# A change to a kernel

A Trainium2 kernel in raw Bass. Each change is traced through the code before it is run; then its result is given, and at the end why.

## The inputs

The reference program's inputs, by name, type and shape:

~~~text
x: float32 [2, 128, 256]
ctx_1024: float32 [2, 2048, 128]
mask_BxS2_bf1: bool [2, 2048]
L0_xattn_Wq: float32 [256, 2048]
L0_xattn_Wk: float32 [128, 1024]
L0_xattn_Wv: float32 [128, 1024]
L0_xattn_Wo: float32 [2048, 256]
L0_attn_W_in: float32 [256, 512]
L0_attn_conv_w: float32 [256, 256, 4]
L0_attn_conv_b: float32 [256]
L0_attn_W_x: float32 [256, 160]
L0_attn_W_dt: float32 [128, 256]
L0_attn_b_dt: float32 [256]
L0_attn_A_log: float32 [256, 16]
L0_attn_D: float32 [256]
L0_attn_W_out: float32 [256, 256]
L0_ffn_w1: float32 [1024, 256]
L0_ffn_w2: float32 [256, 1024]
L1_xattn_Wq: float32 [256, 256]
L1_xattn_bq: float32 [256]
L1_xattn_Wk: float32 [128, 256]
L1_xattn_bk: float32 [256]
L1_xattn_Wv: float32 [128, 256]
L1_xattn_bv: float32 [256]
L1_xattn_Wkv_dca: float32 [128, 512]
L1_xattn_bkv_dca: float32 [512]
L1_xattn_qn_w: float32 [16]
L1_xattn_qn_b: float32 [16]
L1_xattn_kn_w: float32 [16]
L1_xattn_kn_b: float32 [16]
L1_xattn_kn_dca_w: float32 [16]
L1_xattn_kn_dca_b: float32 [16]
L1_xattn_Wo: float32 [256, 256]
L1_xattn_bo: float32 [256]
L1_attn_qkv: float32 [256, 768]
L1_attn_o_proj: float32 [256, 256]
L1_attn_gamma: float32 [256]
L1_attn_beta: float32 [256]
L1_ffn_gate_W_packed: int32 [2048, 128]
L1_ffn_gate_scales: float32 [2048, 8]
L1_ffn_up_W_packed: int32 [2048, 128]
L1_ffn_up_scales: float32 [2048, 8]
L1_ffn_down_W_packed: int32 [256, 1024]
L1_ffn_down_scales: float32 [256, 64]
L2_xattn_Wq: float32 [256, 2048]
L2_xattn_Wk: float32 [128, 1024]
L2_xattn_Wv: float32 [128, 1024]
L2_xattn_Wo: float32 [2048, 256]
L2_attn_q_w: float32 [256, 256]
L2_attn_q_b: float32 [256]
L2_attn_k_w: float32 [256, 256]
L2_attn_k_b: float32 [256]
L2_attn_v_w: float32 [256, 256]
L2_attn_v_b: float32 [256]
L2_attn_o_w: float32 [256, 256]
L2_attn_o_b: float32 [256]
L2_attn_q_norm_gamma: float32 [16]
L2_attn_q_norm_beta: float32 [16]
L2_attn_k_norm_gamma: float32 [16]
L2_attn_k_norm_beta: float32 [16]
L2_ffn_norm_w: float32 [256]
L2_ffn_router_w: float32 [32, 256]
L2_ffn_w1: float32 [32, 256, 256]
L2_ffn_w2: float32 [32, 128, 256]
L2_ffn_sg: float32 [256, 256]
L2_ffn_su: float32 [256, 256]
L2_ffn_sd: float32 [256, 256]
L3_xattn_Wq: float32 [256, 2048]
L3_xattn_Wk: float32 [128, 1024]
L3_xattn_Wv: float32 [128, 1024]
L3_xattn_Wo: float32 [2048, 256]
L3_attn_in_proj_w: float32 [1288, 256]
L3_attn_out_proj_w: float32 [256, 512]
L3_attn_D: float32 [8]
L3_attn_dt_bias: float32 [8]
L3_attn_A_log: float32 [8]
L3_attn_bnorm_w: float32 [128]
L3_attn_cnorm_w: float32 [128]
L3_attn_ln_w: float32 [256]
L3_attn_ln_b: float32 [256]
L3_ffn_gate_w: float32 [8, 256]
L3_ffn_w13: float32 [8, 512, 256]
L3_ffn_w2: float32 [8, 256, 256]
L3_ffn_sw1: float32 [256, 256]
L3_ffn_sw2: float32 [256, 256]
L3_ffn_sw3: float32 [256, 256]
L3_ffn_expert_bias: float32 [8]
~~~

## The kernel

This version passes the check below. Parts that the changes do not touch are left out, as marked.

~~~python
from collections import namedtuple
from contextlib import ExitStack
import numpy as np
import concourse.bass as bass
from concourse import mybir
from concourse.alu_op_type import AluOpType as ALU
ACT = mybir.ActivationFunctionType
AX_X = mybir.AxisListType.X
F32 = mybir.dt.float32
BF16 = mybir.dt.bfloat16
F16 = mybir.dt.float16
I32 = mybir.dt.int32
U8 = mybir.dt.uint8
P = 128
B = 2
D = 256
DC = D // P
T = B * P
CTX = 2048
# ... lines 20 to 25 left out
PARTS = ((0, 0), (0, 1), (1, 0))
SEMS = (33, 65)
def semaphores(nc, stack, prefix, names, numbers=None):
    names = names.split()
    assert numbers is None or len(names) <= len(numbers), (prefix, len(names))
    return namedtuple("Semaphores", names)(*[
        stack.enter_context(nc.semaphore(f"{prefix}_{n}", numbers[i] if numbers else None))
        for i, n in enumerate(names)])
# ... lines 34 to 45 left out
    def sb(name, shape, dt=F32):
        return stack.enter_context(nc.sbuf_tensor(name, shape, dt))
    k.x = sb("x", [P, B, D])
    k.xn = sb("xn", [P, B, D])
    k.xnT = sb("xnT", [P, DC, T])
    k.ident = sb("ident", [P, P])
# ... lines 52 to 55 left out
    k.zero = sb("zero", [P, 1])
    k.causal = sb("causal", [P, P])
    k.upper = sb("upper", [P, P])
    k.hm = sb("hm", [P, 16])
# ... lines 60 to 66 left out
    k.ctxT = sb("ctxT", [P, 2, B, CTX], F16)
    k.arena = [sb(f"arena{i}", [P, ARENA]) for i in range(2)]
    k.ps = stack.enter_context(nc.psum_tensor("ps", [P, 8, 512], F32))
# ... lines 70 to 76 left out
    free = [i for i in range(256) if nc.free_contains(i)]
# ... lines 78 to 85 left out
        last = k.nc.vector.bn_stats(k.stats[:, b, :], x[:, b, :])
    chain(last)
    for b in range(B):
        last = k.nc.vector.bn_aggr(k.mv[:, b, :], k.stats[:, b, :])
# ... lines 90 to 92 left out
    chain = Chain(dve, g.dve_chain, k.dve_n)
# ... lines 94 to 98 left out
        last = nc.vector.tensor_scalar(out[:, b, :], x[:, b, :], k.mv[:, b, 0:1], k.rstd[:, 0, b:b + 1],
                                       ALU.subtract, ALU.mult)
# ... lines 101 to 107 left out
    chain = Chain(dve, g.dve_chain, k.dve_n)
# ... lines 109 to 114 left out
    for out, which in ((twice, 1), (once, 0)):
# ... lines 116 to 126 left out
def keep_busy(k, bank, count, data=None):
    for _ in range(count):
        k.nc.tensor.matmul(k.ps[:, bank, :], k.identh[:], k.ctxT[:, 0, 0, 0:512] if data is None else data,
                           start=True, stop=True)
def xT_tensor(k, pe, src, bank, n, cols=None):
    pe.wait_ge(k.g.xn_ready, n + 1)
    for c in range(DC):
        for b in range(B):
            part = src[:, b, c * P:(c + 1) * P] if cols is None else src[:, b, c:D:DC]
            last = k.nc.tensor.transpose(k.ps[:, bank, c * T + b * P:c * T + (b + 1) * P], part, k.ident[:])
    last.then_inc(k.g.xnT_psum, 1)
# ... lines 138 to 142 left out
    at = 0
# ... lines 144 to 146 left out
        dst = k.arena[slot][:, at:at + n]
# ... lines 148 to 169 left out
    at, out = 0, []
# ... lines 171 to 176 left out
def flat(ap):
    return ap.rearrange("p a b -> p (a b)")
# ... lines 179 to 184 left out
QUP, PUP = 64.0, 1024.0
# ... lines 186 to 202 left out
    ps = k.ps
# ... lines 204 to 209 left out
        def sb(nm, shape, dt=F32):
            return stack.enter_context(nc.sbuf_tensor(f"{name}_{nm}", shape, dt))
# ... lines 212 to 215 left out
        bias = sb("bias", [P, B, CTX], BF16)
# ... lines 217 to 241 left out
        s_read = (s.s_read0, s.s_read1)
# ... lines 243 to 360 left out
                def turn_last(part):
                    done = (s.p_high, s.p_low)[part]
                    for half in range(2):
                        pe.wait_ge(done, 2 * XH * B - 1 + half)
                        for t in range(KT // 2):
                            at = (half * KT // 2 + t) * P
                            last = nc.tensor.transpose(TURNED[2 * part + half][:, t, :],
                                                       pp[:, 1, part, at:at + P], k.identh[:])
                        last.then_inc(s.last_psum, 1)
# ... lines 370 to 678 left out
    nc, g, ps, n = k.nc, k.g, k.ps, k.ln
# ... lines 680 to 686 left out
        def sb(nm, shape, dt=F32):
            return stack.enter_context(nc.sbuf_tensor(f"{name}_{nm}", shape, dt))
# ... lines 689 to 708 left out
        sel = k.arena[slot][0:COPIES, own + 3 * NHALF * T:own + 3 * NHALF * T + MN * P].bitcast(BF16)\
# ... lines 710 to 959 left out
    nc, g, ps, n = k.nc, k.g, k.ps, k.ln
# ... lines 961 to 964 left out
        def sb(nm, shape, dt=F32):
            return stack.enter_context(nc.sbuf_tensor(f"{name}_{nm}", shape, dt))
# ... lines 967 to 976 left out
        back = sb("back", [P, 2, B])
# ... lines 978 to 1088 left out
    nc, g, ps, n = k.nc, k.g, k.ps, k.ln
# ... lines 1090 to 1092 left out
        def sb(nm, shape, dt=F32):
            return stack.enter_context(nc.sbuf_tensor(f"{name}_{nm}", shape, dt))
# ... lines 1095 to 1211 left out
    nc, g, ps, n = k.nc, k.g, k.ps, k.ln
# ... lines 1213 to 1222 left out
        def sb(nm, shape, dt=F32):
            return stack.enter_context(nc.sbuf_tensor(f"{name}_{nm}", shape, dt))
# ... lines 1225 to 1228 left out
        sel = sb("sel", [8, P])
# ... lines 1230 to 1324 left out
                def products(first, end):
                    for q in range(first, end):
                        dve.wait_ge(s.gelu_ready, q + 1)
                        nc.vector.scalar_tensor_tensor(inter[:, q, :], ps[:, BANKS[q % RING], T:], FP4_UNIT,
                                                       gelu[:, q % RING, :], ALU.mult, ALU.mult)\
                            .then_inc(s.inter_ready, 1)
# ... lines 1331 to 1351 left out
NH, HW = 16, 16
H_EPS = 1e-6
HS = 0.25
def over_heads(v, heads=NH):
    return v.rearrange("p (a d) -> p a d", a=1).broadcast_to([P, heads, HW])
def per_head(v):
    return v.rearrange("p (h a) -> p h a", a=1).broadcast_to([v.shape[0], v.shape[1], HW])
def heads_layer(k, name, slot, loaded, stage_loads):
    nc, g, ps, n = k.nc, k.g, k.ps, k.ln
    wq, wk, wv, wo, cols, bq, bk, bv, bo = pieces(k, slot, (DC * D,) * 4 + (4,) + (D,) * 4)
    wq, wk, wv, wo = (c3(w, DC) for w in (wq, wk, wv, wo))
    GROUPS = B * NH // 4
    with ExitStack() as stack:
        def sb(nm, shape, dt=F32):
            return stack.enter_context(nc.sbuf_tensor(f"{name}_{nm}", shape, dt))
# ... lines 1367 to 1371 left out
        st = sb("st", [P, B, 2, 2 * NH])
# ... lines 1373 to 1381 left out
        with nc.Block() as block:
# ... lines 1383 to 1413 left out
                def scores(u):
                    b, c, half = u // 4, u // 2 % 2, u % 2
                    pe.wait_ge(s.qT_ready, b + 1)
                    pe.wait_ge(s.km_ready, 2 * b + half + 1)
                    if u >= 2:
                        pe.wait_ge(s.p_cent, u - 1)
                    nc.tensor.matmul(ps[:, 6 + u % 2, :], qT[:, b, c, :],
                                     km[:, b, c, 4 * half:4 * half + 4, :].rearrange("p h t -> p (h t)"),
                                     start=True, stop=True).then_inc(s.s_psum, 1)
# ... lines 1423 to 1501 left out
            def _(dve):
# ... lines 1503 to 1525 left out
                for b in range(B):
                    var = st[:, b, 1, :]
# ... lines 1528 to 1568 left out
def moe_layer(k, name, slot, loaded, stage_loads):
    nc, g, ps, n = k.nc, k.g, k.ps, k.ln
# ... lines 1571 to 1573 left out
    with ExitStack() as stack:
        def sb(nm, shape, dt=F32):
            return stack.enter_context(nc.sbuf_tensor(f"{name}_{nm}", shape, dt))
# ... lines 1577 to 1606 left out
        with nc.Block() as block:
# ... lines 1608 to 1663 left out
            def _(act):
                def w_high(e):
# ... lines 1666 to 1719 left out
            def _(dve):
# ... lines 1721 to 1724 left out
                def w_low(e):
# ... lines 1726 to 1773 left out
                def wide(v):
                    return v.rearrange("p (b a) -> p b a", a=1).broadcast_to(full)
# ... lines 1776 to 1811 left out
LAST = 16
# ... lines 1813 to 1818 stand in the diff
QS_AT = 2304
# ... lines 1820 to 1823 left out
def fine_xattn_layer(k, name, slot, loaded, stage_loads):
    nc, g, ps, n = k.nc, k.g, k.ps, k.ln
    wq, wkv, wdca, wo, cols, bq, bkv, bdca, bo, qnw, qnb, knw, knb = pieces(
        k, slot, (DC * D, 2 * D, 2 * D, DC * D, 2, D, 2 * D, 2 * D, D, D, D, D, D))
    wq, wo = c3(wq, DC), c3(wo, DC)
    GROUPS = B * KT // FGR
    wkv_h, bkv_h = (w.rearrange("p (h e) -> p h e", h=NH) for w in (wkv, bkv))
    v = k.arena[slot][:, V_AT:V_AT + B * KT * VW].rearrange("p (t n) -> p t n", t=B * KT)
    v_heads = v[:, :, 0:NH * (HW + 1)].rearrange("p t (h e) -> p t h e", h=NH)
    other = k.arena[1 - slot]
# ... lines 1834 to 1843 stand in the diff
        ks0 = other[:, KS_AT:].bitcast(F16).rearrange("p (t a y) -> p t a y", t=KT, a=8)
        ks1 = sb("ks1", [P, KT, 8, P], F16)
# ... lines 1846 to 1850 left out
        wdp = pslot[0][:, 512:1024].bitcast(F16).rearrange("p (a n) -> p a n", a=2)
        bhigh = pslot[0][0:2, 1024:1280].bitcast(F16)
        brow = pslot[0][0:2, 1280:1536].bitcast(F16)
        bmask = pslot[0][0:2, 1536:2048]
# ... lines 1855 to 1857 left out
        kstack = pslot[2].bitcast(F16).rearrange("p (u t h a d) -> p u t h a d", u=2, t=FGR, h=NH, a=4)
        late = ks1[:, KT // 2:, :, :].rearrange("p t a y -> p (t a y)").bitcast(F32)
# ... lines 1860 to 1869 stand in the diff
        o = k.xn
# ... lines 1871 to 1882 stand in the diff
        mm = sb("mm", [P, 4])
        mh = sb("mh", [P, 8], F16)
# ... lines 1885 to 1888 left out
        S_BANK = (4, 5, 6)
        ST_BANK = (0, 1, 2)
        O_BANK = (7, 3)
        turned = (s.turned0, s.turned1)
# ... lines 1893 to 1896 left out
        with nc.Block() as block:
            @block.sync
            def _(sp):
                stage_loads(sp)
                for gi in range(GROUPS):
                    tile = FGR * gi
                    if gi == GROUPS * 3 // 4:
                        sp.wait_ge(s.q_turned, 16)
                        sp.wait_ge(s.qT_psum, 1)
                        sp.wait_ge(s.dT_psum, 1)
                        sp.wait_ge(s.vrep_psum, 1)
                    sp.wait_ge(s.k_low, gi + 1)
# ... lines 1909 to 1915 stand in the diff
                                               qstack.rearrange("p n a d -> p (n a d)")).then_inc(s.q_turned, 16)
            @block.gpsimd
# ... lines 1918 to 1924 stand in the diff
                    nc.gpsimd.memset(kstack[:, :, :, j::4, 2, j:8:4].rearrange("p u t h d -> p (u t) h d"), -M_UNIT)
                nc.gpsimd.memset(kstack[:, :, :, :, 2, 8:10].rearrange("p u t h d -> p (u t h) d"), 1.0)
                done(nc.gpsimd.memset(gone[:], 0.0))
                done(nc.gpsimd.affine_select(out=gone[:], in_=gone[:], compare_op=ALU.is_ge, fill=-AWAY, base=P - LAST - 1,
# ... lines 1929 to 1937 stand in the diff
                    return w.rearrange("p (a n) -> p a n", a=1).broadcast_to([P, B, D])
                qr = q.rearrange("p b h d -> p b (h d)")
                for gi in range(GROUPS):
# ... lines 1941 to 1948 left out
                    nc.gpsimd.tensor_tensor(mine[:, :, 1, :], knf[:, gi % 2, :, :, :].rearrange("p t h d -> p (t h) d"),
                                            high, ALU.subtract).then_inc(s.k_low, 1)
# ... lines 1951 to 1971 stand in the diff
                def products(gi):
                    if gi >= 2:
                        pe.wait_ge(s.kn_ready, gi - 1)
                        pe.wait_ge(s.v_ready, gi - 1)
                    for t in range(FGR):
                        tile = FGR * gi + t
                        for a, (cp, wpart) in enumerate(PARTS):
                            nc.tensor.matmul(ps[:, 2 * (gi % 2) + t, :],
                                             k.ctxT[:, cp, tile // KT, tile % KT * P:(tile % KT + 1) * P],
                                             wp[:, wpart, :], start=(a == 0), stop=False)
                def offsets(gi):
# ... lines 1983 to 1995 stand in the diff
                def maxima_turned(G):
# ... lines 1997 to 2002 stand in the diff
# ... lines 2003 to 2047 left out
                pe.wait_ge(s.b_ready, 1)
                pe.wait_ge(s.set, 1)
                offsets(0)
# ... lines 2051 to 2065 stand in the diff
                            for c in range(DC):
# ... lines 2067 to 2079 stand in the diff
                            for b in range(B):
                                last = nc.tensor.transpose(ps[:, 4, c * T + b * P:c * T + (b + 1) * P],
# ... lines 2082 to 2103 stand in the diff
                        for b in range(B):
                            for c in range(DC):
                                at = DC * b + c
# ... lines 2107 to 2134 stand in the diff
                pe.wait_ge(s.v_ready, GROUPS)
# ... lines 2136 to 2142 stand in the diff
                        turn_out(3, 0, (0, 1), O_BANK[(G + 1) % 2])
                    if at == 3 and G + 1 < SETS:
# ... lines 2145 to 2151 stand in the diff
                    if step:
# ... lines 2153 to 2168 left out
            def _(act):
# ... lines 2170 to 2176 left out
                for gi in range(GROUPS):
# ... lines 2178 to 2180 left out
                    nc.scalar.activation(sqt[:, gi % 2, :, :, :], banks(gi)[:, :, :, 0:HW], ACT.Square,
                                         bias=k.zero[:]).then_inc(s.sq_ready, 1)
# ... lines 2183 to 2189 stand in the diff
                        ln_scalar(k, act, n)
                    else:
# ... lines 2192 to 2224 stand in the diff
                    for j in (32, 96):
                        nc.scalar.copy(qs[j:j + 8, b, a:a + 2, :],
                                       ps[j:j + 8, O_BANK[G % 2], 0:P].rearrange("p (a q) -> p a q", a=1)
                                       .broadcast_to([8, 2, P])).then_inc(s.m_set, 1)
# ... lines 2229 to 2247 left out
                for step in range(STEPS):
                    G, at = step // 4, step % 4
                    if step >= 3:
# ... lines 2251 to 2256 stand in the diff
                            copy_out(0, 0, (0, 1), O_BANK[(G + 1) % 2])
# ... lines 2258 to 2264 left out
            def _(dve):
# ... lines 2266 to 2274 left out
                nc.vector.tensor_scalar(wp[:, 0, :], wkv, QUP, None, ALU.mult).then_inc(s.w_high, 1)
                dve.wait_ge(s.w_high, 1)
# ... lines 2277 to 2286 stand in the diff
                    dve.wait_ge(s.sq_ready, gi + 1)
                    nc.vector.tensor_reduce(kst[:, gi % 2, :], sqt[:, gi % 2, :, :, :]
                                            .rearrange("p t h d -> p (t h) d"), AX_X, ALU.add).then_inc(s.var_ready, 1)
                def scale(gi):
# ... lines 2291 to 2294 left out
                    for t in range(FGR):
                        last = nc.vector.tensor_tensor(knf[:, gi % 2, t, :, :], banks(gi)[:, t, :, 0:HW],
                                                       per_head(kst[:, gi % 2, t * NH:(t + 1) * NH]), ALU.mult)
# ... lines 2298 to 2306 stand in the diff
                        ln_vector(k, dve, k.x, k.xn, LN_EPS, n)
                        chain.n = k.dve_n
                    elif gi == 1:
                        nc.vector.tensor_scalar(wdp[:, 0, :], wdca, QUP, None, ALU.mult).then_inc(s.w_high, 1)
# ... lines 2311 to 2352 stand in the diff
                        nc.vector.tensor_copy(qstack[:, :, 2, 8], qb[:]).then_inc(s.aux_ready, 1)
# ... lines 2354 to 2364 stand in the diff
                                at = b * D + c * P
                                last = nc.vector.tensor_tensor(vdb[:, b, c, :, :],
# ... lines 2367 to 2391 stand in the diff
                def maximum(G):
                    dve.wait_ge(s.s_read, 16 * G + 16)
# ... lines 2394 to 2399 left out
                def gather(G, bank):
# ... lines 2401 to 2406 left out
                    nc.vector.tensor_tensor(mine, part[:].rearrange("p j d -> p (j d)"), mine, ALU.add)\
# ... lines 2408 to 2431 stand in the diff
                gather(SETS - 1, 5)
# ... lines 2433 to 2439 left out
def ssd_layer(k, name, slot, loaded, stage_loads):
    nc, g, ps, n = k.nc, k.g, k.ps, k.ln
# ... lines 2442 to 2445 left out
    with ExitStack() as stack:
        def sb(nm, shape, dt=F32):
            return stack.enter_context(nc.sbuf_tensor(f"{name}_{nm}", shape, dt))
# ... lines 2449 to 2463 left out
        A = sb("A", [P, SH])
# ... lines 2465 to 2690 left out
    at = SPARE + (e - 1 if e < 4 else e - 4) * WE // 2
# ... lines 2692 to 2721 left out
    chain = Chain(dve, g.dve_chain, k.dve_n)
    for j in range(PIECES // 2, PIECES):
        dve.wait_ge(g.w_added, PIECES // 2 * (e // 4) + j - PIECES // 2 + 1)
        last = nc.vector.tensor_tensor(y[j], y[j], r[j], ALU.subtract)
# ... lines 2726 to 2732 left out
    chain = Chain(pool, g.pool_chain, k.pool_n)
# ... lines 2734 to 2765 left out
    k.turned = k.arena[own][:, TURNED:TURNED + FE * WE // 2].bitcast(BF16).rearrange("p (e j q) -> p e j q", e=FE, q=P)
# ... lines 2767 to 2769 left out
def fp8_layer(k, name, slot, loaded, stage_loads):
    nc, g, ps, n = k.nc, k.g, k.ps, k.ln
# ... lines 2772 to 2774 left out
    with ExitStack() as stack:
        def sb(nm, shape, dt=F32):
            return stack.enter_context(nc.sbuf_tensor(f"{name}_{nm}", shape, dt))
# ... lines 2778 to 2951 left out
                def wide(v, shape):
                    return v.rearrange("p (b a) -> p b a", a=1).broadcast_to(shape)
# ... lines 2954 to 3048 left out
    at = ARENA - 2 * B * CTX + b * CTX
# ... lines 3050 to 3101 left out
        k.stack = stack
# ... lines 3103 to 3119 left out
        for at, (build, name, _) in enumerate(plan):
# ... lines 3121 to 3181 left out
    cols = [np.tile(L("L1_xattn_" + w), 8).reshape(P, 1) for w in ("kn_dca_w", "kn_dca_b")]
# ... lines 3183 to 3202 left out
~~~

## The check

Each version is built for the chip and then run in the instruction-level simulator with its race detector on. The run must end, and the outputs must be finite and agree with the reference within bounds. A version can fail by a data race, a semaphore race, a deadlock, NaN or inf, wrong values, a read of memory that it has not written, or a refusal by the build. The simulator fills memory that was never written with NaN and refuses most reads of bytes that still belong to an earlier tile.

## Change 1, to the kernel above

~~~diff
--- before.py
+++ after.py
@@ -1813,6 +1813,7 @@
 FGR = 2
 SETS = 8
 STEPS = 4 * SETS
+EARLY = 11
 AHEAD = 5
 VW = 288
 V_AT = 4612
@@ -1834,10 +1835,10 @@
     with ExitStack() as stack:
         def sb(nm, shape, dt=F32):
             return stack.enter_context(nc.sbuf_tensor(f"{name}_{nm}", shape, dt))
-        s = semaphores(nc, stack, name, "wc_ready b_high b_masked b_ready w_high w_low pool_done set "
+        s = semaphores(nc, stack, name, "wc_ready b_split b_ready w_high w_low pool_done set "
                  "kv_psum sq_ready v_ready var_ready std_ready kn_ready k_high k_low turned0 turned1 q_turned "
-                 "q_psum q_added qvar qstd qn_ready q1_ready q2_ready q_high q_stacked aux_ready qT_psum qT_ready "
-                 "d_psum d_added dvar dstd dn_ready dT_psum dT_ready dm_ready vrep_psum vb_ready ds_psum dcent dexp dp_ready "
+                 "q_psum q_added q_centred q_squared qvar qstd qn_ready q1_ready q2_ready q_high q_stacked aux_ready qT_psum qT_ready "
+                 "d_psum d_centred d_squared dvar dstd dn_ready dT_psum dT_ready dm_ready vrep_psum vb_ready ds_psum dcent dexp dp_ready "
                  "dpT_psum dpT_ready do_psum do_ready "
                  "s_ready s_read m_ready m_psum m_set st_ready p_ready mixed o_copied o_psum o_ready oT_psum oT_ready out_psum",
                  k.turns[slot])
@@ -1860,10 +1861,10 @@
         q = late[:, 0:512].rearrange("p (b h d) -> p b h d", b=B, h=NH)
         qsq = late[:, 512:1024].rearrange("p (n d) -> p n d", d=HW)
         q2 = late[:, 1024:1536].rearrange("p (n d) -> p n d", d=HW)
-        kvd = late[0:LAST, 1536:2560].rearrange("p (b j h d) -> p b j h d", b=B, j=2, h=NH)
+        kvd = late[0:B * LAST, 1536:2048].rearrange("p (j h d) -> p j h d", j=2, h=NH)
         qstack = late[:, 2560:3584].bitcast(F16).rearrange("p (n a d) -> p n a d", a=4, d=HW)
         kdm = wkv.rearrange("p (a h y) -> p a h y", a=B * DC, h=8)
-        dsq = wdca[0:LAST, :].rearrange("p (b h d) -> p b h d", b=B, h=NH)
+        dsq = wdca[0:B * LAST, 0:D].rearrange("p (h d) -> p h d", h=NH)
         vdb = flat(wq).rearrange("p (b c h d) -> p b c h d", b=B, c=DC, h=8)
         pd = flat(k.xn[:]).rearrange("p (n y) -> p n y", y=LAST)
         pdT = flat(k.xnT[:]).rearrange("p (b c q) -> p b c q", b=B, c=DC)
@@ -1871,12 +1872,12 @@
         qst = sb("qst", [P, 2, B * NH])
         qb = sb("qb", [P, B * NH])
         kst = sb("kst", [P, 2, FGR * NH])
-        dst = sb("dst", [LAST, 2, B, NH])
-        sel = sb("sel", [LAST, P])
-        kdT = sb("kdT", [P, B * DC, LAST])
+        dst = sb("dst", [B * LAST, 2, NH])
+        sel = sb("sel", [B * LAST, B, P])
+        kdT = sb("kdT", [P, DC, B, LAST])
         dmx = sb("dmx", [P, 2 * NH])
         onesh = sb("onesh", [2, P], F16)
-        eps = sb("eps", [P, 1])
+        eps = sb("eps", [P, 2])
         gone = sb("gone", [P, NH], F16)
         wm = sb("wm", [P, 2, NH])
         mx = sb("mx", [P, 2, 4, 4])
@@ -1909,7 +1910,7 @@
                     sp.dma_start_transpose(
                         ks[tile // KT][:, tile % KT:tile % KT + FGR, :, :].rearrange("p t a y -> p (t a) y"),
                         kstack[:, gi % 2, :, :, :, :].rearrange("p t h a d -> p (t h a d)")).then_inc(turned[gi % 2], 16)
-                    if gi == 10:
+                    if gi == 7:
                         sp.wait_ge(s.q_stacked, 1)
                         sp.wait_ge(s.aux_ready, 2)
                         sp.dma_start_transpose(qs.rearrange("p b a q -> p (b a) q"),
@@ -1918,7 +1919,8 @@
             def _(pool):
                 done = Chain(pool, s.pool_done, 0)
                 nc.gpsimd.memset(onesh[:], 1.0).then_inc(s.set, 1)
-                nc.gpsimd.memset(eps[:], H_EPS * QUP * QUP).then_inc(s.set, 1)
+                nc.gpsimd.memset(eps[:, 0:1], H_EPS * QUP * QUP)
+                nc.gpsimd.memset(eps[:, 1:2], H_EPS).then_inc(s.set, 1)
                 pool.wait_ge(s.b_ready, 1)
                 done(nc.gpsimd.memset(kstack[:, :, :, :, 2, :].rearrange("p u t h d -> p (u t h) d"), 0.0))
                 for j in range(4):
@@ -1929,9 +1931,11 @@
                                              pattern=[[0, NH]], channel_multiplier=-1))
                 done(nc.gpsimd.memset(qstack[:, :, 2, :], 0.0))
                 nc.gpsimd.memset(qstack[:, :, 2, 10:11], AWAY).then_inc(s.set, 1)
-                nc.gpsimd.tensor_copy(sel[:].rearrange("p (h y) -> p h y", h=8),
-                                      k.ident[0:LAST, 0:LAST].rearrange("p (a y) -> p a y", a=1)
-                                      .broadcast_to([LAST, 8, LAST])).then_inc(s.set, 1)
+                for b in range(B):
+                    last = nc.gpsimd.tensor_copy(sel[:, b, :].rearrange("p (h y) -> p h y", h=8),
+                                                 k.ident[0:B * LAST, b * LAST:(b + 1) * LAST]
+                                                 .rearrange("p (a y) -> p a y", a=1).broadcast_to([B * LAST, 8, LAST]))
+                last.then_inc(s.set, 1)
                 nc.gpsimd.memset(v_heads[:, :, :, HW:], 1.0)
                 nc.gpsimd.memset(v[:, :, NH * (HW + 1):], 0.0)
                 def row_of(w):
@@ -1951,21 +1955,22 @@
                     if gi == 4:
                         pool.wait_ge(s.qn_ready, 1)
                         done(nc.gpsimd.tensor_tensor(qr, qr, row_of(qnw), ALU.mult))
+                        nc.gpsimd.tensor_tensor(qr, qr, row_of(qnb), ALU.add).then_inc(s.q1_ready, 1)
                     if gi == 5:
-                        nc.gpsimd.tensor_tensor(qr, qr, row_of(qnb), ALU.add).then_inc(s.q1_ready, 1)
                         pool.wait_ge(s.q1_ready, 1)
-                    if gi == 6:
                         nc.gpsimd.tensor_tensor(q2.rearrange("p (b h) d -> p b (h d)", b=B), qr, row_of(knw), ALU.mult)\
                             .then_inc(s.q2_ready, 1)
                         nc.gpsimd.tensor_tensor(qsq.rearrange("p (b h) d -> p b (h d)", b=B), qr, row_of(knb), ALU.mult)\
                             .then_inc(s.q2_ready, 1)
-                    if gi == 8:
+                    if gi == 6:
                         pool.wait_ge(s.q_high, 1)
                         nc.gpsimd.tensor_copy(qstack[:, :, 1, :], qstack[:, :, 0, :])
                         nc.gpsimd.tensor_tensor(qstack[:, :, 3, :], q2, qstack[:, :, 0, :], ALU.subtract)\
                             .then_inc(s.q_stacked, 1)
-            def s_banks(e):
-                return [(2 * e + which, S_BANK[(2 * e + which) % 3]) for which in range(2)]
+            def s_task(task):
+                quarter, pair, which = task // 4, task // 2 % 2, task % 2
+                G, at = quarter // 4, quarter % 4
+                return G, at, pair, which, S_BANK[task % 3]
             @block.tensor
             def _(pe):
                 wait_weights(k, pe, slot, loaded)
@@ -1983,13 +1988,13 @@
                     for t in range(FGR):
                         last = nc.tensor.matmul(ps[:, 2 * (gi % 2) + t, :], onesh[:], brow, start=False, stop=True)
                     last.then_inc(s.kv_psum, 1)
-                def scores(quarter, pair):
-                    G, at = quarter // 4, quarter % 4
-                    b, a = G // 4, 2 * (G % 4) + pair
-                    for task, bank in s_banks(2 * quarter + pair):
-                        if task >= 3:
-                            pe.wait_ge(s.s_read, task - 2)
-                    for which, (task, bank) in enumerate(s_banks(2 * quarter + pair)):
+                def scores(first, end):
+                    for task in range(first, end):
+                        G, at, pair, which, bank = s_task(task)
+                        b, a = G // 4, 2 * (G % 4) + pair
+                        ahead = task + 1 if which == 0 and task + 1 < end else task
+                        if ahead >= 3:
+                            pe.wait_ge(s.s_read, ahead - 2)
                         nc.tensor.matmul(ps[:, bank, :], qs[half(which), b, a, :],
                                          ks[b][half(which), 4 * at:4 * at + 4, a, :],
                                          start=True, stop=True).then_inc(s.s_ready, 1)
@@ -1997,6 +2002,8 @@
                     pe.wait_ge(s.m_ready, G + 1)
                     if G >= 2:
                         pe.wait_ge(s.o_ready, G - 1)
+                    if G == 1:
+                        pe.wait_ge(s.do_ready, 1)
                     if G == 5:
                         pe.wait_ge(s.oT_ready, 1)
                     for j in (32, 96):
@@ -2051,15 +2058,16 @@
                 offsets(1)
                 keep_busy(k, 7, 5)
                 for gi in range(GROUPS):
-                    if gi == 8:
-                        pe.wait_ge(s.d_added, 1)
-                    if gi < 12:
-                        keep_busy(k, 5 if gi < 3 else 4 if gi < 8 else 6, 3)
-                    if gi + 2 < GROUPS:
-                        products(gi + 2)
-                        offsets(gi + 2)
-                    if gi == 0:
-                        xT_tensor(k, pe, k.xn, 4, n)
+                    if gi == EARLY:
+                        pe.wait_ge(s.q_turned, 16)
+                        for p in range(2):
+                            pe.wait_ge(turned[p], 16 * GROUPS // 4)
+                    if gi >= EARLY:
+                        scores(3 * (gi - EARLY), 3 * (gi - EARLY) + 3)
+                    elif gi >= 8:
+                        keep_busy(k, 6, 3)
+                    else:
+                        keep_busy(k, 4 if gi else 6, 3)
                     if gi == 1:
                         pe.wait_ge(g.xnT_ready, k.xt + 1)
                         for b in range(B):
@@ -2067,13 +2075,29 @@
                                 last = nc.tensor.matmul(ps[:, 7, b * D:(b + 1) * D], k.xnT[:, c, b * P:(b + 1) * P],
                                                         wq[:, c, :], start=(c == 0), stop=(c == DC - 1))
                         last.then_inc(s.q_psum, 1)
+                    if gi + 2 < GROUPS:
+                        products(gi + 2)
+                        offsets(gi + 2)
+                    if gi == 0:
+                        xT_tensor(k, pe, k.xn, 4, n)
                     if gi == 2:
                         pe.wait_ge(s.w_low, 2)
+                        for a, (cp, wpart) in enumerate(PARTS):
+                            last = nc.tensor.matmul(ps[0:B * LAST, 5, :], k.ctxT[:, cp, :, CTX - LAST:],
+                                                    wdp[:, wpart, :], start=(a == 0), stop=(a == len(PARTS) - 1))
+                        last.then_inc(s.d_psum, 1)
+                    if gi == 6:
+                        pe.wait_ge(s.dn_ready, 1)
+                        for c in range(DC):
+                            last = nc.tensor.transpose(ps[:, 5, c * B * LAST:(c + 1) * B * LAST],
+                                                       kvd[:, 0, 8 * c:8 * c + 8, :].rearrange("p h d -> p (h d)"),
+                                                       k.ident[0:B * LAST, 0:B * LAST])
+                        last.then_inc(s.dT_psum, 1)
+                        pe.wait_ge(s.set, 4)
                         for b in range(B):
-                            for a, (cp, wpart) in enumerate(PARTS):
-                                last = nc.tensor.matmul(ps[0:LAST, 5 + b, :], k.ctxT[:, cp, b, CTX - LAST:],
-                                                        wdp[:, wpart, :], start=(a == 0), stop=(a == len(PARTS) - 1))
-                        last.then_inc(s.d_psum, 1)
+                            last = nc.tensor.matmul(ps[:, 7, b * D:(b + 1) * D], sel[:, b, :],
+                                                    kvd[:, 1, :, :].rearrange("p h d -> p (h d)"), start=True, stop=True)
+                        last.then_inc(s.vrep_psum, 1)
                     if gi == 7:
                         pe.wait_ge(s.q1_ready, 1)
                         for c in range(DC):
@@ -2082,22 +2106,7 @@
                                                            q[:, b, 8 * c:8 * c + 8, :].rearrange("p h d -> p (h d)"),
                                                            k.ident[:])
                         last.then_inc(s.qT_psum, 1)
-                    if gi == 10:
-                        pe.wait_ge(s.dn_ready, 1)
-                        for b in range(B):
-                            for c in range(DC):
-                                at = (DC * b + c) * LAST
-                                last = nc.tensor.transpose(ps[:, 5, at:at + LAST],
-                                                           kvd[:, b, 0, 8 * c:8 * c + 8, :]
-                                                           .rearrange("p h d -> p (h d)"), k.ident[0:LAST, 0:LAST])
-                        last.then_inc(s.dT_psum, 1)
-                        pe.wait_ge(s.set, 4)
-                        for b in range(B):
-                            last = nc.tensor.matmul(ps[:, 7, b * D:(b + 1) * D], sel[:],
-                                                    kvd[:, b, 1, :, :].rearrange("p h d -> p (h d)"),
-                                                    start=True, stop=True)
-                        last.then_inc(s.vrep_psum, 1)
-                    if gi == 12:
+                    if gi == 9:
                         pe.wait_ge(s.dm_ready, 1)
                         pe.wait_ge(s.qT_ready, 1)
                         pe.wait_ge(s.vb_ready, 1)
@@ -2107,28 +2116,23 @@
                                 last = nc.tensor.matmul(ps[:, 7, at * P:(at + 1) * P], qT[:, c, b * P:(b + 1) * P],
                                                         kdm[:, at, :, :].rearrange("p h y -> p (h y)"), start=True, stop=True)
                         last.then_inc(s.ds_psum, 1)
-                    if gi == 12:
-                        pe.wait_ge(s.q_turned, 16)
-                        for p in range(2):
-                            pe.wait_ge(turned[p], 16 * GROUPS // 4)
-                    if gi >= 12:
-                        scores(gi - 12, 0)
-                        scores(gi - 12, 1)
-                pe.wait_ge(s.dp_ready, 1)
-                for at in range(B * DC):
-                    last = nc.tensor.transpose(ps[:, 7, at * P:(at + 1) * P],
-                                               pd[:, 8 * at:8 * at + 8, :].rearrange("p h y -> p (h y)"), k.ident[:])
-                last.then_inc(s.dpT_psum, 1)
-                pe.wait_ge(s.dpT_ready, 1)
-                for b in range(B):
-                    for c in range(DC):
-                        last = nc.tensor.matmul(ps[:, 7, b * D + c * P:b * D + (c + 1) * P], pdT[:, b, c, :],
-                                                vdb[:, b, c, :, :].rearrange("p h d -> p (h d)"), start=True, stop=True)
-                last.then_inc(s.do_psum, 1)
-                scores(4, 0)
-                pe.wait_ge(s.do_ready, 1)
+                def turn_last():
+                    pe.wait_ge(s.dp_ready, 1)
+                    for at in range(B * DC):
+                        last = nc.tensor.transpose(ps[:, 3, at * P:(at + 1) * P],
+                                                   pd[:, 8 * at:8 * at + 8, :].rearrange("p h y -> p (h y)"), k.ident[:])
+                    last.then_inc(s.dpT_psum, 1)
+                def mix_last():
+                    pe.wait_ge(s.dpT_ready, 1)
+                    for b in range(B):
+                        for c in range(DC):
+                            last = nc.tensor.matmul(ps[:, 3, b * D + c * P:b * D + (c + 1) * P], pdT[:, b, c, :],
+                                                    vdb[:, b, c, :, :].rearrange("p h d -> p (h d)"), start=True, stop=True)
+                    last.then_inc(s.do_psum, 1)
+                scores(15, 18)
+                pe.wait_ge(s.dcent, 1)
                 maxima_turned(0)
-                scores(4, 1)
+                scores(18, 20)
                 for p in range(2):
                     pe.wait_ge(turned[p], 16 * GROUPS // 2)
                 pe.wait_ge(s.kn_ready, GROUPS)
@@ -2136,7 +2140,11 @@
                 for step in range(STEPS):
                     G, at = step // 4, step % 4
                     if step + AHEAD < STEPS:
-                        scores(step + AHEAD, 0)
+                        scores(4 * (step + AHEAD), 4 * (step + AHEAD) + 2)
+                    if step == 1:
+                        turn_last()
+                    if step == 2:
+                        mix_last()
                     if at == 1 and G >= 1:
                         turn_mixed(G - 1, O_BANK[(G + 1) % 2])
                     if at == 2 and G == 4:
@@ -2145,7 +2153,7 @@
                         maxima_turned(G + 1)
                     scores_turned(step, 0)
                     if step + AHEAD < STEPS:
-                        scores(step + AHEAD, 1)
+                        scores(4 * (step + AHEAD) + 2, 4 * (step + AHEAD) + 4)
                     if step:
                         mix(step - 1, 0)
                     scores_turned(step, 1)
@@ -2183,7 +2191,7 @@
                     nc.scalar.mul(v_heads[:, FGR * gi:FGR * gi + FGR, :, 0:HW], banks(gi)[:, :, :, HW:], 1.0 / QUP)\
                         .then_inc(s.v_ready, 1)
                     act.wait_ge(s.var_ready, gi + 1)
-                    nc.scalar.activation(kst[:, gi % 2, :], kst[:, gi % 2, :], ACT.Sqrt, bias=eps[:],
+                    nc.scalar.activation(kst[:, gi % 2, :], kst[:, gi % 2, :], ACT.Sqrt, bias=eps[:, 0:1],
                                          scale=1.0 / HW)\
                         .then_inc(s.std_ready, 1)
                     if gi == 0:
@@ -2192,33 +2200,42 @@
                         keys_high(gi - 1)
                     if gi == 1:
                         xT_scalar(k, act, k.xnT, 4)
+                    if gi == 2:
+                        act.wait_ge(s.q_centred, 1)
+                        nc.scalar.activation(qsq, q.rearrange("p b h d -> p (b h) d"), ACT.Square, bias=k.zero[:])\
+                            .then_inc(s.q_squared, 1)
+                    if gi == 3:
+                        act.wait_ge(s.qvar, 1)
+                        nc.scalar.activation(qst[:, 1, :], qst[:, 1, :], ACT.Sqrt, bias=eps[:, 1:2], scale=1.0 / HW)\
+                            .then_inc(s.qstd, 1)
+                        act.wait_ge(s.d_centred, 1)
+                        nc.scalar.activation(dsq, kvd[:, 0, :, :], ACT.Square, bias=k.zero[0:B * LAST, :])\
+                            .then_inc(s.d_squared, 1)
                     if gi == 4:
-                        act.wait_ge(s.qvar, 1)
-                        nc.scalar.activation(qst[:, 1, :], qst[:, 1, :], ACT.Sqrt, bias=k.zero[:]).then_inc(s.qstd, 1)
-                    if gi == 7:
+                        act.wait_ge(s.dvar, 1)
+                        nc.scalar.activation(dst[:, 1, :], dst[:, 1, :], ACT.Sqrt, bias=eps[0:B * LAST, 1:2], scale=1.0 / HW)\
+                            .then_inc(s.dstd, 1)
+                    if gi == 6:
                         act.wait_ge(s.q2_ready, 1)
                         act.wait_ge(s.set, 3)
                         nc.scalar.copy(qstack[:, :, 0, :], q2).then_inc(s.q_high, 1)
+                    if gi == 7:
+                        act.wait_ge(s.dT_psum, 1)
+                        nc.scalar.activation(kdT[:].rearrange("p c b y -> p (c b y)"), ps[:, 5, 0:B * DC * LAST], ACT.Identity,
+                                             bias=cols[:, 1:2], scale=cols[:, 0:1]).then_inc(s.dT_ready, 1)
                     if gi == 8:
                         act.wait_ge(s.qT_psum, 1)
                         act.wait_ge(s.b_ready, 1)
                         nc.scalar.copy(flat(qT), ps[:, 4, :]).then_inc(s.qT_ready, 1)
-                    if gi == 9:
-                        act.wait_ge(s.dvar, 1)
-                        nc.scalar.activation(dst[:, 1, :, :], dst[:, 1, :, :], ACT.Sqrt, bias=k.zero[0:LAST, :])\
-                            .then_inc(s.dstd, 1)
-                    if gi == 11:
-                        act.wait_ge(s.dT_psum, 1)
-                        nc.scalar.activation(flat(kdT[:]), ps[:, 5, 0:B * DC * LAST], ACT.Identity,
-                                             bias=cols[:, 1:2], scale=cols[:, 0:1]).then_inc(s.dT_ready, 1)
-                    if gi == 14:
-                        act.wait_ge(s.dcent, 1)
-                        nc.scalar.activation(pd, pd, ACT.Exp, bias=k.zero[:], scale=HS).then_inc(s.dexp, 1)
                 keys_high(GROUPS - 1)
-                act.wait_ge(s.dpT_psum, 1)
-                nc.scalar.copy(pdT.rearrange("p b c q -> p (b c q)"), ps[:, 7, :]).then_inc(s.dpT_ready, 1)
-                act.wait_ge(s.do_psum, 1)
-                nc.scalar.copy(flat(o[:]), ps[:, 7, :]).then_inc(s.do_ready, 1)
+                act.wait_ge(s.dcent, 1)
+                nc.scalar.activation(pd, pd, ACT.Exp, bias=k.zero[:], scale=HS).then_inc(s.dexp, 1)
+                def last_turned():
+                    act.wait_ge(s.dpT_psum, 1)
+                    nc.scalar.copy(pdT.rearrange("p b c q -> p (b c q)"), ps[:, 3, :]).then_inc(s.dpT_ready, 1)
+                def last_mixed():
+                    act.wait_ge(s.do_psum, 1)
+                    nc.scalar.copy(flat(o[:]), ps[:, 3, :]).then_inc(s.do_ready, 1)
                 def set_maxima(G):
                     b, a = G // 4, 2 * (G % 4)
                     act.wait_ge(s.m_psum, G + 1)
@@ -2251,6 +2268,10 @@
                         act.wait_ge(s.mixed, step - 2)
                     for j in range(4):
                         probs(step, j)
+                        if step == 1 and j == 1:
+                            last_turned()
+                        if step == 2 and j == 1:
+                            last_mixed()
                         if at == 3 and j == 1 and G + 1 < SETS:
                             set_maxima(G + 1)
                         if at == 2 and j == 1 and G == 4:
@@ -2277,10 +2298,10 @@
                 nc.vector.scalar_tensor_tensor(wp[:, 1, :], wkv, QUP, wp[:, 0, :], ALU.mult, ALU.subtract)\
                     .then_inc(s.w_low, 1)
                 centre(1, bkv_h)
-                nc.vector.tensor_scalar(bhigh, bkv[0:2, :], QUP, None, ALU.mult).then_inc(s.b_high, 1)
-                dve.wait_ge(s.b_high, 1)
-                nc.vector.tensor_scalar(bmask, bhigh, k.ident[0:2, 1:2], None, ALU.mult).then_inc(s.b_masked, 1)
-                dve.wait_ge(s.b_masked, 1)
+                nc.vector.tensor_scalar(bhigh, bkv[0:2, :], QUP, None, ALU.mult).then_inc(s.b_split, 1)
+                dve.wait_ge(s.b_split, 1)
+                nc.vector.tensor_scalar(bmask, bhigh, k.ident[0:2, 1:2], None, ALU.mult).then_inc(s.b_split, 1)
+                dve.wait_ge(s.b_split, 2)
                 nc.vector.scalar_tensor_tensor(brow, bkv[0:2, :], QUP, bmask, ALU.mult, ALU.subtract)\
                     .then_inc(s.b_ready, 1)
                 def variance(gi):
@@ -2298,9 +2319,7 @@
                     last.then_inc(s.kn_ready, 1)
                 qf = q.rearrange("p b h d -> p (b h) d")
                 mean, var = qst[:, 0, :], qst[:, 1, :]
-                kd = kvd[:, :, 0, :, :]
-                def wide(st):
-                    return st.rearrange("p b (h a) -> p b h a", a=1).broadcast_to([LAST, B, NH, HW])
+                kd = kvd[:, 0, :, :]
                 def beside(gi):
                     if gi == 0:
                         k.dve_n = chain.n
@@ -2311,42 +2330,34 @@
                         dve.wait_ge(s.w_high, 2)
                         nc.vector.scalar_tensor_tensor(wdp[:, 1, :], wdca, QUP, wdp[:, 0, :], ALU.mult, ALU.subtract)\
                             .then_inc(s.w_low, 1)
+                    elif gi == 2:
                         dve.wait_ge(s.q_psum, 1)
-                        for b in range(B):
-                            last = nc.vector.tensor_tensor(q[:, b, :, :].rearrange("p h d -> p (h d)"),
-                                                           ps[:, 7, b * D:(b + 1) * D], bq, ALU.add)
-                        last.then_inc(s.q_added, 1)
-                    elif gi == 2:
-                        dve.wait_ge(s.q_added, 1)
+                        chain(nc.vector.tensor_tensor(q.rearrange("p b h d -> p b (h d)"),
+                                                      ps[:, 7, :].rearrange("p (b n) -> p b n", b=B),
+                                                      bq.rearrange("p (a n) -> p a n", a=1).broadcast_to([P, B, D]), ALU.add))
                         chain(nc.vector.tensor_reduce(mean, qf, AX_X, ALU.add))
                         chain(nc.vector.tensor_scalar(mean, mean, 1.0 / HW, None, ALU.mult))
-                        chain(nc.vector.tensor_tensor(qf, qf, per_head(mean), ALU.subtract))
-                        chain(nc.vector.tensor_tensor(qsq, qf, qf, ALU.mult))
+                        nc.vector.tensor_tensor(qf, qf, per_head(mean), ALU.subtract).then_inc(s.q_centred, 1)
                     elif gi == 3:
-                        chain(nc.vector.tensor_reduce(var, qsq, AX_X, ALU.add))
-                        nc.vector.tensor_scalar(var, var, 1.0 / HW, H_EPS, ALU.mult, ALU.add).then_inc(s.qvar, 1)
+                        dve.wait_ge(s.q_squared, 1)
+                        nc.vector.tensor_reduce(var, qsq, AX_X, ALU.add).then_inc(s.qvar, 1)
+                        dve.wait_ge(s.d_psum, 1)
+                        chain(nc.vector.scalar_tensor_tensor(kvd.rearrange("p j h d -> p (j h d)"), ps[0:B * LAST, 5, :],
+                                                             1.0 / QUP, bdca[0:B * LAST, :], ALU.mult, ALU.add))
+                        chain(nc.vector.tensor_reduce(dst[:, 0, :], kd, AX_X, ALU.add))
+                        chain(nc.vector.tensor_scalar(dst[:, 0, :], dst[:, 0, :], 1.0 / HW, None, ALU.mult))
+                        nc.vector.tensor_tensor(kd, kd, per_head(dst[:, 0, :]), ALU.subtract).then_inc(s.d_centred, 1)
                     elif gi == 4:
                         dve.wait_ge(s.qstd, 1)
                         chain(nc.vector.reciprocal(var, var))
                         nc.vector.tensor_tensor(qf, qf, per_head(var), ALU.mult).then_inc(s.qn_ready, 1)
+                        dve.wait_ge(s.d_squared, 1)
+                        nc.vector.tensor_reduce(dst[:, 1, :], dsq, AX_X, ALU.add).then_inc(s.dvar, 1)
                     elif gi == 5:
-                        dve.wait_ge(s.d_psum, 1)
-                        for b in range(B):
-                            last = nc.vector.scalar_tensor_tensor(kvd[:, b, :, :, :].rearrange("p j h d -> p (j h d)"),
-                                                                  ps[0:LAST, 5 + b, :], 1.0 / QUP, bdca[0:LAST, :],
-                                                                  ALU.mult, ALU.add)
-                        last.then_inc(s.d_added, 1)
+                        dve.wait_ge(s.dstd, 1)
+                        chain(nc.vector.reciprocal(dst[:, 1, :], dst[:, 1, :]))
+                        nc.vector.tensor_tensor(kd, kd, per_head(dst[:, 1, :]), ALU.mult).then_inc(s.dn_ready, 1)
                     elif gi == 6:
-                        dve.wait_ge(s.d_added, 1)
-                        chain(nc.vector.tensor_reduce(dst[:, 0, :, :], kd, AX_X, ALU.add))
-                        chain(nc.vector.tensor_scalar(dst[:, 0, :, :], dst[:, 0, :, :], 1.0 / HW, None, ALU.mult))
-                        chain(nc.vector.tensor_tensor(kd, kd, wide(dst[:, 0, :, :]), ALU.subtract))
-                    elif gi == 7:
-                        chain(nc.vector.tensor_tensor(dsq, kd, kd, ALU.mult))
-                        chain(nc.vector.tensor_reduce(dst[:, 1, :, :], dsq, AX_X, ALU.add))
-                        nc.vector.tensor_scalar(dst[:, 1, :, :], dst[:, 1, :, :], 1.0 / HW, H_EPS, ALU.mult, ALU.add)\
-                            .then_inc(s.dvar, 1)
-                    elif gi == 8:
                         dve.wait_ge(s.q2_ready, 2)
                         chain(nc.vector.tensor_reduce(qb[:], qsq, AX_X, ALU.add))
                         dve.wait_ge(s.set, 3)
@@ -2354,11 +2365,7 @@
                         dve.wait_ge(s.aux_ready, 1)
                         nc.vector.tensor_tensor(qstack[:, :, 2, 9], qb[:], qstack[:, :, 2, 8], ALU.subtract)\
                             .then_inc(s.aux_ready, 1)
-                    elif gi == 9:
-                        dve.wait_ge(s.dstd, 1)
-                        chain(nc.vector.reciprocal(dst[:, 1, :, :], dst[:, 1, :, :]))
-                        nc.vector.tensor_tensor(kd, kd, wide(dst[:, 1, :, :]), ALU.mult).then_inc(s.dn_ready, 1)
-                    elif gi == 11:
+                    elif gi == 7:
                         dve.wait_ge(s.vrep_psum, 1)
                         for b in range(B):
                             for c in range(DC):
@@ -2367,25 +2374,27 @@
                                                                ps[:, 7, at:at + P].rearrange("p (h d) -> p h d", h=8),
                                                                per_head(k.hm[:, 0:8]), ALU.mult)
                         last.then_inc(s.vb_ready, 1)
+                    elif gi == 8:
                         dve.wait_ge(s.dT_ready, 1)
-                        for at in range(B * DC):
-                            last = nc.vector.tensor_tensor(kdm[:, at, :, :],
-                                                           kdT[:, at:at + 1, :].broadcast_to([P, 8, LAST]),
-                                                           per_head(k.hm[:, 0:8]), ALU.mult)
+                        for b in range(B):
+                            for c in range(DC):
+                                last = nc.vector.tensor_tensor(kdm[:, DC * b + c, :, :],
+                                                               kdT[:, c, b:b + 1, :].broadcast_to([P, 8, LAST]),
+                                                               per_head(k.hm[:, 0:8]), ALU.mult)
                         last.then_inc(s.dm_ready, 1)
-                    elif gi == 13:
+                    elif gi == 10:
                         dve.wait_ge(s.ds_psum, 1)
                         sc = ps[:, 7, :].rearrange("p (n y) -> p n y", y=LAST)
                         chain(nc.vector.tensor_reduce(dmx[:], sc, AX_X, ALU.max))
                         nc.vector.tensor_tensor(pd, sc, per_head(dmx[:]), ALU.subtract).then_inc(s.dcent, 1)
-                    elif gi == 15:
-                        dve.wait_ge(s.dexp, 1)
-                        chain(nc.vector.tensor_reduce(dmx[:], pd, AX_X, ALU.add))
-                        chain(nc.vector.reciprocal(dmx[:], dmx[:]))
-                        nc.vector.tensor_tensor(pd, pd, per_head(dmx[:]), ALU.mult).then_inc(s.dp_ready, 1)
-                def maxima(quarter, pair):
-                    G, at = quarter // 4, quarter % 4
-                    for which, (task, bank) in enumerate(s_banks(2 * quarter + pair)):
+                def last_weights():
+                    dve.wait_ge(s.dexp, 1)
+                    chain(nc.vector.tensor_reduce(dmx[:], pd, AX_X, ALU.add))
+                    chain(nc.vector.reciprocal(dmx[:], dmx[:]))
+                    nc.vector.tensor_tensor(pd, pd, per_head(dmx[:]), ALU.mult).then_inc(s.dp_ready, 1)
+                def maxima(first, end):
+                    for task in range(first, end):
+                        G, at, pair, which, bank = s_task(task)
                         dve.wait_ge(s.s_ready, task + 1)
                         nc.vector.tensor_reduce(mx[:, G % 2, 2 * pair + which, at:at + 1], ps[:, bank, :], AX_X, ALU.max)\
                             .then_inc(s.s_read, 1)
@@ -2408,24 +2417,27 @@
                         .then_inc(s.o_ready, 1)
                 for gi in range(GROUPS):
                     variance(gi)
+                    if gi >= 2:
+                        beside(gi)
                     scale(gi)
-                    beside(gi)
-                    if gi >= 12:
-                        maxima(gi - 12, 0)
-                        maxima(gi - 12, 1)
+                    if gi < 2:
+                        beside(gi)
+                    if gi >= EARLY:
+                        maxima(3 * (gi - EARLY), 3 * (gi - EARLY) + 3)
+                maxima(15, 16)
                 maximum(0)
-                maxima(4, 0)
-                maxima(4, 1)
+                maxima(16, 20)
+                last_weights()
                 for b in range(B):
                     last = nc.vector.tensor_tensor(k.x[:, b, :], k.x[:, b, :], bo, ALU.add)
                 chain(last)
-                dve.wait_ge(s.do_ready, 1)
                 for step in range(STEPS):
                     G, at = step // 4, step % 4
                     if step + AHEAD < STEPS:
-                        maxima(step + AHEAD, 0)
-                        maxima(step + AHEAD, 1)
+                        maxima(4 * (step + AHEAD), 4 * (step + AHEAD) + 4)
                     if at == 1 and G >= 1:
+                        if G == 1:
+                            dve.wait_ge(s.do_ready, 1)
                         gather(G - 1, O_BANK[(G + 1) % 2])
                     if at == 2 and G + 1 < SETS:
                         maximum(G + 1)
~~~

### Trace

1. The diff, in order.
- Constants: `EARLY = 11` is new.
- Semaphores: `b_high` and `b_masked` become `b_split`. `d_added` becomes `d_centred` and `d_squared`. `q_centred` and `q_squared` are new.
- Views: `kvd` becomes 32 partitions by 512. `dsq`, `dst`, `sel`, `kdT` and `eps` are reshaped.
- SP: the query transpose moves from gi 10 to gi 7.
- Pool: `eps` gets two values, `sel` two copies, and the query steps move earlier (gi 4, 5, 6).
- PE helpers: `s_task`, `scores(first, end)`, and a `do_ready` wait in `maxima_turned(1)`.
- PE main loop: `keep_busy` banks change, the q matmul comes before `products`, d goes to bank 5, the `dT_psum` turn moves to gi 6 and the `ds_psum` matmul to gi 9, and scores start at gi 11.
- PE tail: `turn_last` and `mix_last` use bank 3 at steps 1 and 2.
- ACT: squares and Sqrt with the new `eps`; last-token copies move to steps 1 and 2.
- DVE: `b_split`, reordered `beside`, `last_weights`, and `maxima` by task.

2. Do the semaphore names still fit? The old list is 8 + 11 + 12 + 14 + 4 + 14 = 63. The change is -1 +2 +1 = +2, so 65. `SEMS = (33, 65)` shows 65 for one slot, and the assert is `len(names) <= len(numbers)`. How `k.turns[slot]` is built is left out, but 65 against 65 fits. `q_added` remains named but is unused, which harms nothing.

3. Shapes of the last-token work. The stationary operand `k.ctxT[:, cp, :, CTX - LAST:]` is [128, 2, 16], giving 32 output rows, matching `ps[0:B * LAST, 5, :]`. Row b*16+y is token y of batch b. `sel[:, b, :]` takes ident rows 0:32 and columns b*16 to b*16+15, so its product picks batch b's tokens. The transpose output columns c*32 + b*16 + y match `kdT` as [c, b, y]. `kvd` columns 1536:2048 hold j, h, d = 2*16*16 = 512. These close.

4. Variances. Previously the vector engine applied `1/HW` and `H_EPS`; now ACT computes Sqrt(var/HW + `eps[:, 1:2]`). The scale and bias do the same arithmetic. `set` reaches 2 only after the second memset, and the ACT wait for it lies in left-out lines. The same-engine memsets touch different columns.

5. PE loop by hand, first trips, bank 4. At gi = 0 the branch is `keep_busy(k, 4 if gi else 6, 3)`, so bank 6. Then `products(2)` and `offsets(2)` run, then `xT_tensor(k, pe, k.xn, 4, n)`. Its transposes fill `ps[:, bank, c * T + b * P:...]` for c, b in 0..1, columns 0 to 511 of bank 4, and the last one does `then_inc(k.g.xnT_psum, 1)`.

6. At gi = 1 the first branch is not taken (gi < EARLY), nor `gi >= 8`. So `keep_busy(k, 4, 3)` runs: three matmuls with `start=True` over `ps[:, 4, :]`, all 512 columns. Only after them comes `pe.wait_ge(g.xnT_ready, k.xt + 1)`. The reader of bank 4 is ACT: `if gi == 1: xT_scalar(k, act, k.xnT, 4)`. Is any wait on PE between the last transpose of gi = 0 and the filler of gi = 1? After `xT_tensor` the remaining branches in the body are for gi 2, 6, 7 and 9, all false. `keep_busy` itself contains no wait. The whole stretch is printed.

7. Could ACT have read already by some other ordering? The transposes are the data ACT wants, so its read must follow them, and nothing PE waits on afterwards shows that ACT finished. PE goes straight from the increment to the filler. The Trainium skill's TensorE page says matmuls start and complete in program order, so the filler lands right behind the transposes. Its PSUM page says a TensorE write and a ScalarE read of one bank and quadrant at once is a collision. The old line used bank 5 for gi < 3, which kept the filler off bank 4 until `xnT_ready` had been waited on. The new line does not. This access is unordered on every schedule.

8. Later fillers: gi 2 to 7 on bank 4 follow the `xnT_ready` wait of gi 1, and the qT transposes at gi 7 come after that trip's filler. From gi 8 the filler is on bank 6, so ACT's qT copy is safe. Bank 5 has no filler, so the d products survive. `scores` task 0 in bank 4 follows `qT_ready` waited on at gi 9.

9. Banks 7 and 3. Bank 7 goes q at gi 1, vrep at gi 6 after `dn_ready` (vector engine gi 5, behind its q read), ds at gi 9 after `vb_ready`, and maxima after `dcent`. `turn_last` on bank 3 follows `pe.wait_ge(s.kn_ready, GROUPS)` and the `v_ready` wait. `mix_last` waits on `dpT_ready`, and `maxima_turned(1)`, on bank 3, waits on `do_ready`. These close.

10. Deadlock check. `beside(2)` waits on `q_psum`, issued at PE gi 1 before `products(3)`. `beside(3)` needs `d_psum` from PE gi 2, after `products(4)`, which needs `kn_ready` 3, given by scale(2). `beside(7)` needs PE gi 6 behind `products(8)`, needing `kn_ready` 7, given by scale(6). `beside(10)` needs gi 9 behind `products(11)`, needing 10, given by scale(9). ACT at gi 3 waits on `d_centred`, set before scale(3). In the tail, tasks 0 to 15 feed `maximum(0)`, which waits on `s_read` 16; PE issues 15 to 17 first. `dexp` waits on `dcent`, and `last_weights` comes before the step loop. `last_turned` at ACT step 1 follows probabilities whose scores PE issues after `turn_last` and before `mix_last`. No cycle appears.

11. SP at gi 7 needs `q_stacked` (Pool gi 6) and `aux_ready` 2 (vector engine gi 6), neither waiting on a gi 7 turn. The `late` area is first overwritten at gi 12, after waits on `qT_psum`, `dT_psum`, `vrep_psum` and `q_turned`.

12. Weighing. The build and wait graph show nothing that stops the run before PE gi = 1. There, filler matmuls into bank 4 are unordered with ACT's read of the transposed `xn` in that bank. If the filler wins, q would also be wrong, but the detector meets the unordered pair first. The forecast is a data race on PSUM bank 4.

Verdict before the run: it fails with a data race (chance of passing: 4 in 100).

### Result

The version was refused by the build.

~~~text
AssertionError: matmul: the stationary operand (lhsT) lowers to [[8192, 128], [2048, 2], [1, 16]], which must be a [K, M] pattern with exactly one free dimension (got 3 dims including the partition dim); slice or rearrange lhsT so its free dims merge (the compiler back end: "RHS AP can only have one free dimension")
  line 3212, in kernel: perceiver_kernel(nc, dram, out.rearrange("b p d -> p b d"))
  line 3135, in perceiver_kernel: build(k, name, at % 2, loaded, loads_for(at + 1))
  line 1974, in fine_xattn_layer: @block.tensor
  line 2086, in _: last = nc.tensor.matmul(ps[0:B * LAST, 5, :], k.ctxT[:, cp, :, CTX - LAST:],
~~~

## Trying a fix

The message refuses `k.ctxT[:, cp, :, CTX - LAST:]` as stationary operand. Its pattern is 128 partitions at step 8192, 2 batches at step 2048 and 16 tokens at step 1. A batch's 16 tokens end 2032 elements before the next batch's, so the free dims cannot merge. The change's joint d product put the batch dim there; step 3 checked only its shape. The repair needs 32 adjacent columns per part. Separate products would write the second batch from partition 16, which is not a legal column tile. Instead, the vector engine packs the columns into `late` 2048:2080, which the narrower `kvd` freed, before the `wdp` low part that raises `w_low` to 2. The bank 4 filler of step 6 is a second fault; at gi 1 it moves to bank 6.

~~~diff
--- before.py
+++ after.py
@@ -1863,4 +1863,5 @@
         q2 = late[:, 1024:1536].rearrange("p (n d) -> p n d", d=HW)
         kvd = late[0:B * LAST, 1536:2048].rearrange("p (j h d) -> p j h d", j=2, h=NH)
+        ctx_last = late[:, 2048:2080].bitcast(F16).rearrange("p (a b y) -> p a b y", a=2, b=B)
         qstack = late[:, 2560:3584].bitcast(F16).rearrange("p (n a d) -> p n a d", a=4, d=HW)
         kdm = wkv.rearrange("p (a h y) -> p a h y", a=B * DC, h=8)
@@ -2068,5 +2069,5 @@
                         keep_busy(k, 6, 3)
                     else:
-                        keep_busy(k, 4 if gi else 6, 3)
+                        keep_busy(k, 4 if gi >= 2 else 6, 3)
                     if gi == 1:
                         pe.wait_ge(g.xnT_ready, k.xt + 1)
@@ -2084,5 +2085,6 @@
                         pe.wait_ge(s.w_low, 2)
                         for a, (cp, wpart) in enumerate(PARTS):
-                            last = nc.tensor.matmul(ps[0:B * LAST, 5, :], k.ctxT[:, cp, :, CTX - LAST:],
+                            last = nc.tensor.matmul(ps[0:B * LAST, 5, :],
+                                                    ctx_last[:, cp, :, :].rearrange("p b y -> p (b y)"),
                                                     wdp[:, wpart, :], start=(a == 0), stop=(a == len(PARTS) - 1))
                         last.then_inc(s.d_psum, 1)
@@ -2327,4 +2329,5 @@
                         chain.n = k.dve_n
                     elif gi == 1:
+                        nc.vector.tensor_copy(ctx_last, k.ctxT[:, :, :, CTX - LAST:])
                         nc.vector.tensor_scalar(wdp[:, 0, :], wdca, QUP, None, ALU.mult).then_inc(s.w_high, 1)
                         dve.wait_ge(s.w_high, 2)
~~~

Each packed part is 32 adjacent F16 columns, so its free dims merge. PE waits for `w_low` 2, which follows the copy on the vector engine, and SP overwrites `late` only after `dT_psum`. Fillers reach bank 4 from gi 2, after `xnT_ready`. No new semaphore or allocation is added. Remaining risks are a hidden use of `late` 2048:2080 in left-out lines, the larger `sel`, and a fault elsewhere that the refusal hid; passing is likelier than not. Chance of passing: 76 in 100.

The patched version passed the check.

The run confirms that the packed operand builds and passes; the patched version was not run on a chip. The patch cures the fault and keeps the joint product, at the cost of one vector copy. Correction to "which the narrower `kvd` freed": the old view was `late[0:LAST, 1536:2560]`, so `kvd` held those columns on 16 partitions only. That nothing left out uses them on the other partitions was assumed. Correction to "needs 32 adjacent columns per part": the message asks for one free dimension, not for adjacent columns. The bank 6 filler was not tested alone.

## Why change 1 failed

By the message's rule, a stationary operand has exactly one free dimension. Two free dims merge when the outer step equals the inner count times the inner step; in this slice of `k.ctxT`, declared `[P, 2, B, CTX]`, the outer step is 2048 and the inner product is 16 times 1, so they do not. The replaced line was protected because it took one batch at a time, `k.ctxT[:, cp, b, CTX - LAST:]`, which leaves a single run of tokens.

On a chip. The build refuses this version, so no program exists and nothing reaches a chip.

The trace in hindsight. Step 3 went wrong. It counted 32 output rows and closed, taking a correct element count for a legal operand.

Step 12 then said that nothing stops the run before PE gi = 1. A build refusal comes before any run, so that ranking falls with step 3.

The race of steps 6 and 7 was never run. In the printed code the filler `keep_busy(k, 4 if gi else 6, 3)` at gi = 1 precedes `pe.wait_ge(g.xnT_ready, k.xt + 1)`, and no printed wait orders it after `xT_scalar(k, act, k.xnT, 4)`, whose body is left out. The patched version does not have it: its filler at gi = 1 is on bank 6. The count of 65 names in step 2 is right.

To carry over. When a change slices a matmul's stationary operand over more than one free dimension, for instance to fold a per-batch loop into one matmul, write out its step and count pairs from the tensor's declaration and check that the free dims merge into one. A matching element count does not show that the operand is legal.
